# A change to a kernel

A Trainium2 kernel in raw Bass. Each change is traced through the code before it is run; then its result is given, and at the end why.

## The inputs

The reference program's inputs, by name, type and shape:

~~~text
x: float32 [64, 32, 128]
ctx_1024: float32 [64, 257, 128]
mask_Bx1xSxS2_bk1: bool [64, 1, 32, 257]
L0_xattn_Wk: float32 [128, 128]
L0_xattn_Wv: float32 [128, 128]
L0_xattn_bv: float32 [128]
L0_xattn_Wq: float32 [128, 128]
L0_xattn_bq: float32 [128]
L0_xattn_Wo: float32 [128, 128]
L0_xattn_bo: float32 [128]
L0_attn_w_in: float32 [256, 128]
L0_attn_b_in: float32 [256]
L0_attn_w_dt: float32 [128, 128]
L0_attn_b_dt: float32 [128]
L0_attn_A_log: float32 [128, 16]
L0_attn_w_B: float32 [16, 128]
L0_attn_b_B: float32 [16]
L0_attn_w_C: float32 [16, 128]
L0_attn_b_C: float32 [16]
L0_attn_D: float32 [128]
L0_attn_w_out: float32 [128, 128]
L0_attn_b_out: float32 [128]
L0_attn_gamma: float32 [128]
L0_attn_beta: float32 [128]
L0_ffn_w1: float32 [512, 128]
L0_ffn_conv_w: float32 [512, 1, 3]
L0_ffn_conv_b: float32 [512]
L0_ffn_w2: float32 [128, 512]
L1_xattn_w_q: float32 [128, 128]
L1_xattn_b_q: float32 [128]
L1_xattn_w_k: float32 [128, 128]
L1_xattn_b_k: float32 [128]
L1_xattn_w_v: float32 [128, 128]
L1_xattn_b_v: float32 [128]
L1_xattn_w_o: float32 [128, 128]
L1_xattn_b_o: float32 [128]
L1_attn_xp_mu: float32 [128]
L1_attn_xp_W1: float32 [160, 128]
L1_attn_xp_W2: float32 [128, 160]
L1_attn_x_bias: float32 [5, 128]
L1_attn_r_W: float32 [512, 128]
L1_attn_w_A: float32 [64, 128]
L1_attn_w_B: float32 [512, 64]
L1_attn_w_b: float32 [512]
L1_attn_k_W: float32 [512, 128]
L1_attn_v_W: float32 [128, 128]
L1_attn_g_A: float32 [64, 128]
L1_attn_g_B: float32 [128, 64]
L1_attn_g_b: float32 [128]
L1_attn_bonus: float32 [4, 128]
L1_attn_gn_w: float32 [128]
L1_attn_gn_b: float32 [128]
L1_attn_o_W: float32 [128, 128]
L1_ffn_router_w: float32 [128, 8]
L1_ffn_router_b: float32 [8]
L1_ffn_w1: float32 [8, 128, 1024]
L1_ffn_w2: float32 [8, 512, 128]
~~~

## The kernel

This version passes the check below. Parts that the changes do not touch are left out, as marked.

~~~python
from contextlib import ExitStack
import numpy as np
import concourse.bass as bass
from concourse import mybir
ALU = mybir.AluOpType
ACT = mybir.ActivationFunctionType
AX = mybir.AxisListType
F32 = mybir.dt.float32
BF16 = mybir.dt.bfloat16
U8 = mybir.dt.uint8
P = 128
B, S, D = 64, 32, 128
T = B * S
NT = T // P
CH = 512
NC = T // CH
TPC = CH // P
K2 = 257
K2P = 258
KW = 86
NSTATE = 16
HID = 512
NH, DK = 16, 8
RH = 4
NE = 8
EPS = 1e-5
MAGIC = 1.5 * 2.0 ** 23
NEG = -(2.0 ** 100)
WCOLS = [("wqT", 128), ("wk", 128), ("wvT", 128), ("woT", 128),
         ("winT", 256), ("wdtT", 128), ("wBT", 16), ("wCT", 16), ("woutT", 128),
         ("w1T", 512), ("w2T", 512),
         ("xq", 128), ("xk", 128), ("xv", 128), ("xo", 128),
         ("rW1T", 160), ("rW2Ta", 128), ("rW2Tb", 128), ("rrT", 512), ("rwAT", 64), ("rwBT", 512),
         ("rkT", 512), ("rvT", 128), ("rgAT", 64), ("rgBT", 128), ("roT", 128), ("router", 8)]
VCOLS = [("bq", 1), ("bv", 1), ("bin", 2), ("bdt", 1), ("alog", 16), ("Dskip", 1),
         ("convw", 12), ("convb", 4),
         ("xbq", 1), ("xbk", 1), ("xbv", 1),
         ("mu", 1), ("xbias", 5), ("wb", 4), ("gb", 1), ("bonus", 4), ("gnw", 1), ("gnb", 1)]
RCOLS = [("bo", 128), ("bout", 128), ("gamma", 128), ("beta", 128), ("xbo", 128),
         ("bB", 16), ("bC", 16), ("rb", 8)]
CCOLS = [("ident", 128), ("headsel", 128), ("heads", NH * 32), ("negsel", 128), ("levels", 5 * 64), ("expert", 9 * 128), ("evals", 8), ("ones", 32)]
def columns(cols):
    at, out = 0, {}
    for name, n in cols:
        out[name] = (at, n)
        at += n
    return out, at
WAT, WN = columns(WCOLS)
VAT, VN = columns(VCOLS)
RAT, RN = columns(RCOLS)
CAT, CN = columns(CCOLS)
LEVELS = [1, 2, 4, 8, 16]
# ... lines 53 to 68 left out
def build_program(nc, x_d, ctxn_d, ctxT_d, mask_d, w_d, v_d, r_d, c_d, we_d, out_d, stop="F"):
    with ExitStack() as ctx:
        def sb(name, shape, dt=F32):
            return ctx.enter_context(nc.sbuf_tensor(name, shape, dt))
        sems = {}
        def sem(name):
            if name not in sems:
                sems[name] = ctx.enter_context(nc.semaphore(name))
            return sems[name]
        psum = ctx.enter_context(nc.psum_tensor("psum", [P, 8 * CH], F32))
        bank = [psum[:, i * CH:(i + 1) * CH] for i in range(8)]
        def banks(i, n):
            return psum[:, i * CH:(i + n) * CH]
        W = sb("weights", [P, WN])
        V = sb("vectors", [P, VN])
        R = sb("rows", [P, RN])
        C = sb("constants", [P, CN])
# ... lines 86 to 94 left out
        AR = 28800
        arena = sb("arena", [P, AR])
        ring = sb("ring", [P, 4, 4 * 3 * D])
        RING_AT = AR - 4 * 4 * K2P
        ctxT_ring = [arena[:, RING_AT + j * 4 * K2P:RING_AT + (j + 1) * 4 * K2P] for j in range(4)]
        def w(name, lo=0, hi=None, rows=P):
            a, n = WAT[name]
            return W[0:rows, a + lo:a + (n if hi is None else hi)]
        def vec(name, j=0):
            return V[:, VAT[name][0] + j:VAT[name][0] + j + 1]
        def row(name):
            return R[:, RAT[name][0]:RAT[name][0] + RAT[name][1]]
        def const(name, lo=0, hi=None):
            a, n = CAT[name]
            return C[:, a + lo:a + (n if hi is None else hi)]
        ident = const("ident")
        class Room:
            def __init__(self, at=0):
                self.at = at
            def take(self, n, dt=F32):
                words = n if dt == F32 else (n + 1) // 2
                a = arena[:, self.at:self.at + words]
                self.at += words
                assert self.at <= AR, self.at
                return a if dt == F32 else a.bitcast(dt)
        chain = {"dve": 0, "act": 0, "pool": 0}
        def link(eng, name, ins):
            chain[name] += 1
            ins.then_inc(sem(name + "_chain"), 1)
            eng.wait_ge(sem(name + "_chain"), chain[name])
# ... lines 125 to 141 left out
        def ln_pool(pool, k):
            for c in range(NC):
                pool.wait_ge(sem("ln_var"), NC * k + c + 1)
                pool.tensor_tensor(ln_rstd[:, 4 * c:4 * c + 4], ln_var[:, 4 * c:4 * c + 4], neg_half[:, :],
                                   ALU.pow).then_inc(sem("ln_rstd"), 1)
        def ln_pe(pe, k, kt):
            for c in range(NC):
                pe.wait_ge(sem("ln_xn"), NC * k + c + 1)
                if c >= 2:
                    pe.wait_ge(sem("ln_T"), NC * kt + c - 1)
                for t in range(4):
                    ins = pe.transpose(bank[6 + c % 2][:, t * P:(t + 1) * P], xn_tok[:, 4 * c + t, :], ident)
                ins.then_inc(sem("ln_tr"), 1)
        def ln_act(act, kt):
            for c in range(NC):
                act.wait_ge(sem("ln_tr"), NC * kt + c + 1)
                act.activation(xnT[:, c * CH:(c + 1) * CH], bank[6 + c % 2][:, :], ACT.Copy)\
                   .then_inc(sem("ln_T"), 1)
        ra = Room()
        a_qT = ra.take(T)
        a_ctxn = [ring[:, j, :].rearrange("p (b k d) -> p b k d", b=4, k=3) for j in range(4)]
        a_ctxT = ctxT_ring
        a_qk = [ra.take(P) for _ in range(2)]
        a_nmax = [ra.take(1) for _ in range(2)]
# ... lines 166 to 172 left out
        def a_load(sp, j, g):
            sp.dma_start(a_ctxn[j][0:KW], ctxn_d[bass.ds(g, 1), :, :].rearrange("g p (b k d) -> p (g b) k d", b=4, k=3))\
              .then_inc(sem(f"a_ctx{j}"), 16)
            sp.dma_start(a_ctxT[j], ctxT_d[bass.ds(g, 1), :, :].rearrange("g p k -> p (g k)"))\
              .then_inc(sem(f"a_ctx{j}"), 16)
        def a_sp(sp):
            for j in range(4):
                a_load(sp, j, j)
            with sp.Fori(0, NT // 4 - 1) as r:
                i = r * 4
                for j in range(4):
                    sp.wait_ge(sem("a_pv"), i + j + 1)
                    a_load(sp, j, i + 4 + j)
        def a_pe(pe):
# ... lines 187 to 192 left out
            with pe.Fori(0, NT // 4) as r:
                i = r * 4
                for pair in (0, 2):
# ... lines 196 to 199 left out
                    for u in (0, 1):
# ... lines 201 to 203 left out
                        for b in range(4):
                            ins = pe.matmul(bank[u][32 * b:32 * b + 32, 0:K2], a_qk[u][:, 32 * b:32 * b + 32],
                                            a_ctxT[j][:, b * K2P:b * K2P + K2], start=True, stop=True)
                        ins.then_inc(sem("a_s"), 1)
                    for u in (0, 1):
# ... lines 209 to 229 left out
        def a_act(act):
            ln_act(act, 0)
            for c in range(NC):
                act.wait_ge(sem("a_qproj"), c + 1)
                act.activation(a_qT[:, c * CH:(c + 1) * CH], bank[c][:, :], ACT.Identity, bias=vec("bq"))\
                   .then_inc(sem("a_qT"), 1)
            with act.Fori(0, NT // 2) as r:
# ... lines 237 to 241 left out
                for u in (0, 1):
                    act.wait_ge(sem("a_max"), i + u + 1)
                    act.activation(a_p[u][:, 0:K2], bank[u][:, 0:K2], ACT.Exp, bias=a_nmax[u],
                                   accum_out=a_sum[u]).then_inc(sem("a_exp"), 1)
                for u in (0, 1):
# ... lines 247 to 249 left out
                for u in (0, 1):
                    act.wait_ge(sem("a_v"), i + u + 1)
                    act.activation(a_av[u], bank[6 + u][:, P:2 * P], ACT.Identity, bias=vec("bv"))\
                       .then_inc(sem("a_av"), 1)
        def a_pool(pool):
            ln_pool(pool, 0)
# ... lines 256 to 290 left out
        HT = T // 2
# ... lines 292 to 297 left out
        def steps(a):
            return a.rearrange("p (b s) -> p b s", s=S)
# ... lines 300 to 353 left out
        def b_act(act):
            ln_act(act, 1)
            for c in range(NC):
                act.wait_ge(sem("b_xsp"), c + 1)
                act.activation(b_xs[:, c * CH:(c + 1) * CH], bank[c], ACT.Identity, bias=vec("bin", 0))\
                   .then_inc(sem("b_xs"), 1)
                act.wait_ge(sem("b_zp"), c + 1)
                act.activation(b_z[:, c * CH:(c + 1) * CH], bank[4 + c % 2], ACT.Silu, bias=vec("bin", 1))\
                   .then_inc(sem("b_z"), 1)
            for c in range(NC):
                act.wait_ge(sem("b_relu"), c + 1)
                act.activation(b_t1[:, c * CH:(c + 1) * CH], bank[c], ACT.Abs, bias=vec("bdt"))\
                   .then_inc(sem("b_abs"), 1)
            act.activation(b_aexp, V[:, VAT["alog"][0]:VAT["alog"][0] + NSTATE], ACT.Exp)\
               .then_inc(sem("b_aexp"), 1)
            act.wait_ge(sem("b_abs"), NC)
            link(act, "act", act.activation(b_t2, b_t1, ACT.Exp, scale=-1.0))
            act.activation(b_t1, b_t2, ACT.Ln, bias=1.0).then_inc(sem("b_log1p"), 1)
            act.wait_ge(sem("b_dt"), 1)
            act.wait_ge(sem("b_azero"), 1)
# ... lines 374 to 378 left out
        def b_dve(dve):
# ... lines 380 to 383 left out
            for c in range(NC):
                dve.wait_ge(sem("b_dtp"), c + 1)
                dve.tensor_scalar(b_dt[:, c * CH:(c + 1) * CH], bank[c], vec("bdt"), 0.0, ALU.add, ALU.max)\
                   .then_inc(sem("b_relu"), 1)
            dve.wait_ge(sem("b_aexp"), 1)
# ... lines 389 to 391 left out
            dve.tensor_tensor(b_dtx, b_dt, b_xs, ALU.mult).then_inc(sem("b_dt"), 1)
            dve.tensor_scalar(b_y, b_xs, vec("Dskip"), None, ALU.mult).then_inc(sem("b_skip"), 1)
            dve.wait_ge(sem("b_dt"), 1)
            dve.wait_ge(sem("row_load"), 16)
# ... lines 396 to 460 left out
        def quant_scales(dve, at, n, which):
            m, s, d = c_m[:, at:at + n], c_s[:, at:at + n], c_dq[:, at:at + n]
            link(dve, "dve", dve.tensor_scalar(m, m, 1e-5, None, ALU.max))
            link(dve, "dve", dve.reciprocal(s, m))
            dve.tensor_scalar(d, m, 1.0 / 127.0, c_wmean[:, which:which + 1], ALU.mult, ALU.mult)
            link(dve, "dve", dve.tensor_scalar(s, s, 127.0, None, ALU.mult))
        def c_pool(pool):
            ln_pool(pool, 3)
        def c_dve(dve):
# ... lines 470 to 489 left out
                link(dve, "dve", dve.tensor_reduce(c_m[:, tiles], xn_tok[:, tiles, :], AX.X, ALU.max,
                                                   apply_absolute_value=True))
                quant_scales(dve, 4 * c, 4, 0)
                dve.nop().then_inc(sem("c_scale"), 1)
                for t in range(4 * c, 4 * c + 4):
                    ins = dve.tensor_scalar(c_qf[:, t, :], xn_tok[:, t, :], c_s[:, t:t + 1], MAGIC, ALU.mult, ALU.add)
                link(dve, "dve", ins)
                dve.tensor_scalar(c_q[:, tiles, :], c_qf[:, tiles, :], MAGIC, None, ALU.subtract)\
                   .then_inc(sem("c_q"), 1)
            def conv(j):
                for n, (tap, lo) in enumerate(((0, 0), (2, 2))):
                    dve.wait_ge(sem("c_mid"), j + 1)
                    if n:
                        dve.wait_ge(sem("c_left"), j + 1)
                    dve.scalar_tensor_tensor(out=steps(c_t[j % 2]), in0=c_hp[j % 2][:, :, lo:lo + S],
                                             scalar=vec("convw", 3 * j + tap), in1=steps(c_t[j % 2]),
                                             op0=ALU.mult, op1=ALU.add)\
                       .then_inc(sem("c_right" if n else "c_left"), 1)
            for j in range(4):
                for c in range(NC):
                    k = 4 * j + c
                    dve.wait_ge(sem("c_h"), k + 1)
                    dve.wait_ge(sem("c_R"), c + 1)
                    if j >= 2:
                        dve.wait_ge(sem("c_right"), j - 1)
                    dve.tensor_tensor(c_hp[j % 2][:, 16 * c:16 * c + 16, 1:S + 1], steps(bank[k % 4]),
                                      steps(c_R[:, c * CH:(c + 1) * CH]), ALU.mult).then_inc(sem("c_hp"), 1)
                if j >= 1:
                    conv(j - 1)
            conv(3)
            for g in range(NC):
                for t in range(4):
                    dve.wait_ge(sem("c_ht"), 4 * g + t + 1)
                    ins = dve.tensor_reduce(c_m[:, NT + 4 * g + t:NT + 4 * g + t + 1], bank[t], AX.X, ALU.max,
                                            apply_absolute_value=True)
                link(dve, "dve", ins)
                quant_scales(dve, NT + 4 * g, 4, 1)
                dve.nop().then_inc(sem("c_scale2"), 1)
                for t in range(4):
                    dve.wait_ge(sem("c_q2f"), 4 * g + t + 1)
                    if g >= 1:
                        dve.wait_ge(sem("c_q2t"), 4 * (g - 1) + t + 1)
                    dve.tensor_scalar(c_q2[t], c_q2f[t], MAGIC, None, ALU.subtract).then_inc(sem("c_q2"), 1)
                for t in range(4):
                    tt = 4 * g + t
                    dve.wait_ge(sem("c_o"), tt + 1)
                    ins = dve.scalar_tensor_tensor(out=x_tok[:, tt, :], in0=bank[6 + t % 2][:, 0:D],
                                                   scalar=c_dq[:, NT + tt:NT + tt + 1], in1=x_tok[:, tt, :],
                                                   op0=ALU.mult, op1=ALU.add)
                    ins.then_inc(sem("c_x"), 1)
                dve.wait_ge(sem("c_x"), 4 * g + 4)
                dve.nop().then_inc(sem("x_done"), 1)
        def c_pe(pe):
            pe.wait_ge(sem("c_wsum"), 1)
            pe.matmul(bank[0][:, 0:2], c_ones, c_wsum, start=True, stop=True).then_inc(sem("c_wtot"), 1)
            pe.wait_ge(sem("c_identb"), 1)
            for c in range(NC):
                pe.wait_ge(sem("c_scale"), c + 1)
                for t in range(4):
                    ins = pe.matmul(bank[4 + c % 2][:, t * P:(t + 1) * P],
                                    c_dq[:, 4 * c + t:4 * c + t + 1].broadcast_to([P, P]), ident,
                                    start=True, stop=True)
                ins.then_inc(sem("c_Rp"), 1)
                pe.wait_ge(sem("c_q"), c + 1)
                for t in range(4):
                    ins = pe.transpose(bank[6 + c % 2][:, t * 64:(t + 1) * 64].bitcast(BF16), c_q[:, 4 * c + t, :],
                                       c_identb)
                ins.then_inc(sem("c_qt"), 1)
                if c >= 1:
                    pe.wait_ge(sem("c_R"), c)
                    pe.wait_ge(sem("c_qT"), c)
            pe.wait_ge(sem("c_wq"), 2)
            for k in range(16):
                j, c = k // 4, k % 4
                pe.wait_ge(sem("c_qT"), c + 1)
                if k >= 4:
                    pe.wait_ge(sem("c_hp"), k - 3)
                pe.matmul(bank[k % 4], c_w1q[:, j * P:(j + 1) * P], c_qT[:, c * CH:(c + 1) * CH],
                          start=True, stop=True).then_inc(sem("c_h"), 1)
            pe.wait_ge(sem("c_hp"), 16)
            pe.wait_ge(sem("c_hs"), 4)
            def to_tokens(tt):
                for j in range(4):
                    ins = pe.transpose(bank[tt % 4][:, j * P:(j + 1) * P], c_hs[j][:, tt * P:(tt + 1) * P], ident)
                ins.then_inc(sem("c_ht"), 1)
            for tt in range(4):
                to_tokens(tt)
            for tt in range(NT):
                pe.wait_ge(sem("c_q2"), tt + 1)
                if tt >= 2:
                    pe.wait_ge(sem("c_q2T"), tt - 1)
                for j in range(4):
                    ins = pe.transpose(bank[4 + tt % 2][:, j * 64:(j + 1) * 64].bitcast(BF16),
                                       c_q2[tt % 4][:, j * P:(j + 1) * P], c_identb)
                ins.then_inc(sem("c_q2t"), 1)
                pe.wait_ge(sem("c_q2T"), tt + 1)
                if tt >= 2:
                    pe.wait_ge(sem("c_x"), tt - 1)
                for j in range(4):
                    ins = pe.matmul(bank[6 + tt % 2][:, 0:D], c_q2T[tt % 4][:, j, :], c_w2q[:, j * P:(j + 1) * P],
                                    start=(j == 0), stop=(j == 3))
                ins.then_inc(sem("c_o"), 1)
                if tt + 4 < NT:
                    to_tokens(tt + 4)
        def c_act(act):
            for c in range(NC):
                act.wait_ge(sem("c_Rp"), c + 1)
                act.activation(c_R[:, c * CH:(c + 1) * CH], bank[4 + c % 2], ACT.Copy).then_inc(sem("c_R"), 1)
                act.wait_ge(sem("c_qt"), c + 1)
                act.activation(c_qT[:, c * CH:(c + 1) * CH], bank[6 + c % 2][:, 0:CH // 2].bitcast(BF16), ACT.Copy)\
                   .then_inc(sem("c_qT"), 1)
            def silu(j):
                act.wait_ge(sem("c_right"), j + 1)
                act.activation(c_hs[j], c_t[j % 2], ACT.Silu).then_inc(sem("c_hs"), 1)
            for j in range(4):
                if j >= 2:
                    silu(j - 2)
                    act.wait_ge(sem("c_hs"), j - 1)
                act.wait_ge(sem("c_hp"), 4 * j + 4)
                act.activation(steps(c_t[j % 2]), c_hp[j % 2][:, :, 1:S + 1], ACT.Identity,
                               scale=vec("convw", 3 * j + 1), bias=vec("convb", j)).then_inc(sem("c_mid"), 1)
            silu(2)
            silu(3)
            for g in range(NC):
                act.wait_ge(sem("c_scale2"), g + 1)
                for t in range(4):
                    tt = 4 * g + t
                    if g >= 1:
                        act.wait_ge(sem("c_q2"), tt - 3)
                    act.activation(c_q2f[t], bank[t], ACT.Copy, scale=c_s[:, NT + tt:NT + tt + 1], bias=MAGIC)\
                       .then_inc(sem("c_q2f"), 1)
                for t in range(4):
                    tt = 4 * g + t
                    act.wait_ge(sem("c_q2t"), tt + 1)
                    act.activation(c_q2T[t], bank[4 + tt % 2][:, 0:CH // 2].bitcast(BF16)
                                   .rearrange("p (k n) -> p k n", k=4), ACT.Copy).then_inc(sem("c_q2T"), 1)
        rd = Room()
        d_qT, d_aT = rd.take(T), rd.take(T)
        d_qb = [rd.take(4 * P) for _ in range(2)]
        d_mb = [rd.take(K2 + 1, BF16) for _ in range(2)]
        d_neg = rd.take(P, BF16)
        d_kT = [rd.take(K2P) for _ in range(2)]
        d_v = [rd.take(3 * P).rearrange("p (k n) -> p k n", k=3) for _ in range(2)]
        d_p = [rd.take(4 * K2P).rearrange("p (c k) -> p c k", c=4) for _ in range(2)]
        d_nmax = [rd.take(4) for _ in range(2)]
        d_sum = [rd.take(4) for _ in range(2)]
        d_rs = [rd.take(4) for _ in range(2)]
        d_pT = [rd.take(4 * 3 * P).rearrange("p (c k n) -> p c k n", c=4, k=3) for _ in range(2)]
        d_tmp = rd.take(P)
        d_msk = [rd.take(68).bitcast(U8) for _ in range(4)]
        assert rd.at <= RING_AT
        STEPS = B // 4 - 1
        def d_load(sp, j, r):
            sp.dma_start(ctxT_ring[j][:, 0:K2P],
                         ctxT_d[bass.ds(r, 1), :, j * K2P:(j + 1) * K2P].rearrange("g p k -> p (g k)"))\
              .then_inc(sem(f"d_ctx{j}"), 16)
            for c in range(4):
                sp.dma_start(d_msk[j][32 * c:32 * c + 32, 0:K2],
                             mask_d[bass.ds(4 * r + j, 1), :, :].rearrange("g s k -> s (g k)"))\
                  .then_inc(sem(f"d_ctx{j}"), 16)
        def d_sp(sp):
            sp.wait_ge(sem("x_done"), 2 * NC)
            for j in range(4):
                d_load(sp, j, 0)
            with sp.Fori(0, STEPS) as r:
                for j in range(4):
                    sp.wait_ge(sem("d_vp"), r * 4 + j + 1)
                    sp.wait_ge(sem("d_mb"), r * 4 + j + 1)
                    d_load(sp, j, r + 1)
        def d_pool(pool):
            ln_pool(pool, 4)
            pool.wait_ge(sem("ln_xn"), 5 * NC)
            pool.tensor_tensor(x_tok[:, :, :], x_tok[:, :, :],
                               row("xbo").unsqueeze(1).broadcast_to([P, NT, D]), ALU.add)\
                .then_inc(sem("d_xbo"), 1)
            pool.wait_ge(sem("d_qT"), NC)
            def operands(b, j, r):
                pool.wait_ge(sem(f"d_ctx{j}"), r * 80 + 80)
                pool.tensor_tensor(d_qb[j % 2].rearrange("p (h s) -> p h s", h=NH),
                                   const("heads").rearrange("p (h s) -> p h s", h=NH),
                                   d_qT[:, bass.ds(b * S, S)].unsqueeze(1).broadcast_to([P, NH, S]),
                                   ALU.mult)
                pool.tensor_copy(d_mb[j % 2][:, 0:K2], d_msk[j][:, 0:K2]).then_inc(sem("d_mb"), 1)
            operands(0, 0, 0)
            operands(1, 1, 0)
            with pool.Fori(0, STEPS) as r:
                for j in range(4):
                    pool.wait_ge(sem("d_s"), r * 8 + 2 * j + 2)
                    operands(r * 4 + j + 2, (j + 2) % 4, r + (j + 2) // 4)
            for j in range(2):
                pool.wait_ge(sem("d_s"), STEPS * 8 + 2 * j + 2)
                operands(STEPS * 4 + j + 2, j + 2, STEPS)
        def d_pe(pe):
            ln_pe(pe, 4, 2)
            for c in range(NC):
                pe.wait_ge(sem("ln_T"), 2 * NC + c + 1)
                pe.matmul(bank[c], w("xq"), xnT[:, c * CH:(c + 1) * CH], start=True, stop=True)\
                  .then_inc(sem("d_qp"), 1)
            pe.wait_ge(sem("d_neg"), 1)
            pe.wait_ge(sem("d_qT"), NC)
            def project_k(b, j, r, first=False):
                pe.wait_ge(sem(f"d_ctx{j}"), r * 80 + 80)
                if not first:
                    pe.wait_ge(sem("d_v"), b)
                pe.matmul(bank[7][:, 0:K2P], w("xk"), ctxT_ring[j][:, 0:K2P], start=True, stop=True)\
                  .then_inc(sem("d_kp"), 1)
            def project_v(b, j):
                pe.wait_ge(sem("d_kT"), b + 1)
                for k in range(3):
                    ins = pe.matmul(bank[7][0:KW, k * P:(k + 1) * P], ctxT_ring[j][:, k * KW:(k + 1) * KW],
                                    w("xv"), start=True, stop=True)
                ins.then_inc(sem("d_vp"), 1)
            def scores(b, j, half, first=False):
                if half == 0:
                    pe.wait_ge(sem("d_mb"), b + 1)
                    pe.wait_ge(sem("d_kT"), b + 1)
                if not first:
                    pe.wait_ge(sem("d_exp"), b * 2 - 1 + half)
                for c in (2 * half, 2 * half + 1):
                    pe.matmul(bank[c][:, 0:K2], d_qb[j % 2][:, c * P:(c + 1) * P], d_kT[j % 2][:, 0:K2],
                              start=True, stop=False)
                    ins = pe.matmul(bank[c][:, 0:K2], d_neg, d_mb[j % 2][:, 0:K2], start=False, stop=True)
                ins.then_inc(sem("d_s"), 1)
            def transposed(b, j, c):
                if c % 2 == 0:
                    pe.wait_ge(sem("d_pn"), b * 2 + 1 + c // 2)
                if c >= 2:
                    pe.wait_ge(sem(("d_pTv", "d_pTa")[c % 2]), b * 2 + 1)
                for k in range(3):
                    ins = pe.transpose(bank[4 + c % 2][0:KW, k * P:(k + 1) * P],
                                       d_p[j % 2][:, c, k * KW:(k + 1) * KW], ident)
                ins.then_inc(sem("d_t"), 1)
            def averages(b, j):
                pe.wait_ge(sem("d_v"), b + 1)
                pe.wait_ge(sem("d_pTv"), b * 2 + 2)
                pe.wait_ge(sem("d_pTa"), b * 2 + 2)
                pe.wait_ge(sem("d_diag"), b + 1)
                for k in range(3):
                    for c in range(4):
                        ins = pe.matmul(bank[6][32 * c:32 * c + 32, 0:P], d_v[j % 2][0:KW, k, 32 * c:32 * c + 32],
                                        d_pT[j % 2][0:KW, c, k, :], start=(k == 0), stop=(k == 2))
                ins.then_inc(sem("d_pv"), 1)
            def step(b, j, r, left=3, first=False):
                n, jn = b + 1, (j + 1) % 4
                if left > 0:
                    scores(n, jn, 0)
                if not first:
                    averages(b - 1, j - 1)
                transposed(b, j, 0)
                transposed(b, j, 1)
                if left > 0:
                    scores(n, jn, 1)
                    project_v(n, jn)
                transposed(b, j, 2)
                transposed(b, j, 3)
                if left > 1:
                    project_k(b + 2, (j + 2) % 4, r + (j + 2) // 4)
            project_k(0, 0, 0, first=True)
            project_v(0, 0)
            scores(0, 0, 0, first=True)
            scores(0, 0, 1, first=True)
            project_k(1, 1, 0)
            step(0, 0, 0, first=True)
            with pe.Fori(0, STEPS) as r:
                for j in range(1, 5):
                    step(r * 4 + j, j, r)
            for j in range(1, 4):
                step(STEPS * 4 + j, j, STEPS, left=3 - j)
            averages(B - 1, 3)
            pe.wait_ge(sem("d_aT"), B)
            for c in range(NC):
                for t in range(4):
                    tt = 4 * c + t
                    ins = pe.matmul(bank[c][:, t * P:(t + 1) * P], d_aT[:, tt * P:(tt + 1) * P], w("xo"),
                                    start=True, stop=True)
                ins.then_inc(sem("d_out"), 1)
        def d_act(act):
            ln_act(act, 2)
            def keys(b, j):
                act.wait_ge(sem("d_kp"), b + 1)
                act.activation(d_kT[j % 2], bank[7][:, 0:K2P], ACT.Identity, bias=vec("xbk")).then_inc(sem("d_kT"), 1)
            def values(b, j):
                act.wait_ge(sem("d_vp"), b + 1)
                act.activation(d_v[j % 2][0:KW], bank[7][0:KW, 0:3 * P].rearrange("p (k n) -> p k n", k=3), ACT.Copy)\
                   .then_inc(sem("d_v"), 1)
            def exps(b, j, half):
                act.wait_ge(sem("d_max"), b * 2 + 1 + half)
                for c in (2 * half, 2 * half + 1):
                    ins = act.activation(d_p[j % 2][:, c, 0:K2], bank[c][:, 0:K2], ACT.Exp,
                                         bias=d_nmax[j % 2][:, c:c + 1], accum_out=d_sum[j % 2][:, c:c + 1])
                ins.then_inc(sem("d_exp"), 1)
            def out_of_bank_5(b, j, c):
                act.wait_ge(sem("d_t"), b * 4 + c + 1)
                act.activation(d_pT[j % 2][0:KW, c], bank[5][0:KW, 0:3 * P].rearrange("p (k n) -> p k n", k=3), ACT.Copy)\
                   .then_inc(sem("d_pTa"), 1)
            def step(b, j, left=3):
                jn = (j + 1) % 4
                if left > 0:
                    exps(b + 1, jn, 0)
                out_of_bank_5(b, j, 1)
                if left > 0:
                    exps(b + 1, jn, 1)
                    values(b + 1, jn)
                out_of_bank_5(b, j, 3)
                if left > 1:
                    keys(b + 2, (j + 2) % 4)
            keys(0, 0)
            values(0, 0)
            exps(0, 0, 0)
            exps(0, 0, 1)
            keys(1, 1)
            step(0, 0)
            with act.Fori(0, STEPS) as r:
                for j in range(1, 5):
                    step(r * 4 + j, j)
            for j in range(1, 4):
                step(STEPS * 4 + j, j, left=3 - j)
        def d_dve(dve):
            ln_dve(dve, 4, x_tok, lambda c: dve.wait_ge(sem("x_done"), NC + c + 1))
            dve.tensor_copy(d_neg, const("negsel")).then_inc(sem("d_neg"), 1)
            for u in range(2):
                ins = dve.memset(d_p[u][:, :, K2], 0.0)
            link(dve, "dve", ins)
            for c in range(NC):
                dve.wait_ge(sem("d_qp"), c + 1)
                dve.tensor_scalar(d_qT[:, c * CH:(c + 1) * CH], bank[c], vec("xbq"), float(DK) ** -0.5,
                                  ALU.add, ALU.mult).then_inc(sem("d_qT"), 1)
            def maxima(b, j, half):
                dve.wait_ge(sem("d_s"), b * 2 + 1 + half)
                cs = slice(2 * half, 2 * half + 2)
                dve.tensor_reduce(d_nmax[j % 2][:, cs],
                                  banks(2 * half, 2).rearrange("p (c k) -> p c k", c=2)[:, :, 0:K2],
                                  AX.X, ALU.max, negate=True).then_inc(sem("d_max"), 1)
            def normalised(b, j, half):
                cs = slice(2 * half, 2 * half + 2)
                dve.wait_ge(sem("d_exp"), b * 2 + 1 + half)
                dve.reciprocal(d_rs[j % 2][:, cs], d_sum[j % 2][:, cs]).then_inc(sem("d_rs"), 1)
                dve.wait_ge(sem("d_rs"), b * 2 + 1 + half)
                for c in (2 * half, 2 * half + 1):
                    ins = dve.tensor_scalar(d_p[j % 2][:, c, 0:K2], d_p[j % 2][:, c, 0:K2],
                                            d_rs[j % 2][:, c:c + 1], None, ALU.mult)
                ins.then_inc(sem("d_pn"), 1)
            def out_of_bank_4(b, j, c):
                dve.wait_ge(sem("d_t"), b * 4 + c + 1)
                dve.tensor_copy(d_pT[j % 2][0:KW, c], bank[4][0:KW, 0:3 * P].rearrange("p (k n) -> p k n", k=3))\
                   .then_inc(sem("d_pTv"), 1)
            def own_blocks(b):
                dve.wait_ge(sem("d_pv"), b + 1)
                dve.scalar_tensor_tensor(out=d_tmp, in0=bank[6][:, 0:P], scalar=vec("xbv"), in1=const("headsel"),
                                         op0=ALU.add, op1=ALU.mult).then_inc(sem("d_diag"), 1)
            def folded(b):
                dve.wait_ge(sem("d_diag"), b + 2)
                dve.tensor_reduce(d_aT[:, bass.ds(b * S, S)], d_tmp.rearrange("p (h s) -> p s h", h=4),
                                  AX.X, ALU.add).then_inc(sem("d_aT"), 1)
            def step(b, j, first=False, last=False):
                jn = (j + 1) % 4
                if not last:
                    maxima(b + 1, jn, 0)
                if not first:
                    own_blocks(b - 1)
                out_of_bank_4(b, j, 0)
                if not first:
                    folded(b - 1)
                if not last:
                    maxima(b + 1, jn, 1)
                    normalised(b + 1, jn, 0)
                out_of_bank_4(b, j, 2)
                if not last:
                    normalised(b + 1, jn, 1)
            dve.nop().then_inc(sem("d_diag"), 1)
            maxima(0, 0, 0)
            maxima(0, 0, 1)
            normalised(0, 0, 0)
            normalised(0, 0, 1)
            step(0, 0, first=True)
            with dve.Fori(0, STEPS) as r:
                for j in range(1, 5):
                    step(r * 4 + j, j)
            for j in range(1, 4):
                step(STEPS * 4 + j, j, last=(j == 3))
            own_blocks(B - 1)
            folded(B - 1)
            dve.wait_ge(sem("d_xbo"), 1)
            for c in range(NC):
                dve.wait_ge(sem("d_out"), c + 1)
                dve.tensor_tensor(x_tok[:, 4 * c:4 * c + 4, :], bank[c].rearrange("p (t d) -> p t d", d=D),
                                  x_tok[:, 4 * c:4 * c + 4, :], ALU.add).then_inc(sem("x_done"), 1)
        re_ = Room()
        e_r, e_k, e_e = (re_.take(RH * T) for _ in range(3))
        e_vT, e_sg = re_.take(T), re_.take(T)
        flat = ring[:, :, :].rearrange("p a b -> p (a b)")
        e_delta, e_xlA = flat[:, 0:T], flat[:, T:2 * T]
        e_xi = [flat[:, 2 * T + i * CH:2 * T + (i + 1) * CH] for i in range(2)]
        e_tan = [flat[0:64, 2 * T + (2 + i) * CH:2 * T + (3 + i) * CH] for i in range(2)]
        e_xlB = xn_tok[:, :, :].rearrange("p t d -> p (t d)")
        e_at = [flat[:, i * HT:(i + 1) * HT] for i in range(2)]
        e_vt = flat[:, T:2 * T]
        e_ruk = [e_xlB, flat[:, 2 * T:3 * T]]
        e_w = xnT[:, :]
        MIX = ("r", "w", "k", "v", "g")
        units = [(c, n) for c in range(NC) for n in range(5)]
        outs = []
        for q, (c, n) in enumerate(units):
            if MIX[n] == "r":
                outs += [(q, "r", h, "act") for h in range(RH)]
            elif MIX[n] == "k":
                outs += [(q, "k", h, "dve") for h in range(RH)]
            elif MIX[n] == "w":
                outs += [(q, "wA", 0, "act")] + [(q, "w", h, "act") for h in range(RH)]
            elif MIX[n] == "v":
                outs += [(q, "v", 0, "dve")]
            else:
                outs += [(q, "gA", 0, "act"), (q, "g", 0, "act")]
        out_count = []
        seen = {"act": 0, "dve": 0}
        for o in outs:
            seen[o[3]] += 1
            out_count.append((o[3], seen[o[3]]))
        tan_index = {}
        for q, kind, _, _ in outs:
            if kind in ("wA", "gA"):
                tan_index[q] = len(tan_index)
        def chunk(a, c):
            return a[:, c * CH:(c + 1) * CH]
        def head_chunk(a, h, c):
            return a[:, h * T + c * CH:h * T + (c + 1) * CH]
        def sides(a, n):
            return a.rearrange("p (b s n) -> p b s n", s=2, n=n)
        jobs = [(l, h) for l in range(len(LEVELS)) for h in range(RH)]
        def e_pool(pool):
            ln_pool(pool, 5)
            for l in range(len(LEVELS) - 1):
                n = LEVELS[l]
                for h in range(RH):
                    i = l * RH + h
                    k = sides(e_k[:, h * T:(h + 1) * T], n)
                    e = sides(e_e[:, h * T:(h + 1) * T], n)
                    pool.wait_ge(sem("e_a"), i + 1)
                    if l:
                        pool.wait_ge(sem("e_T"), i - RH + 1)
                        pool.wait_ge(sem("e_K"), i - RH + 1)
                    pool.tensor_tensor(k[:, :, 0, :], k[:, :, 0, :],
                                       e[:, :, 1, 0:1].broadcast_to([P, T // 2 // n, n]), ALU.mult)\
                        .then_inc(sem("e_K"), 1)
                    pool.wait_ge(sem("e_R"), i + 1)
                    pool.wait_ge(sem("e_K"), i + 1)
                    pool.tensor_tensor(e[:, :, 0, 0], e[:, :, 0, 0], e[:, :, 1, 0], ALU.mult)\
                        .then_inc(sem("e_T"), 1)
            ln_pool(pool, 6)
        def e_pe(pe):
            ln_pe(pe, 5, 3)
            o = [0]
            def product(lhsT, rhs, m=P):
                if o[0] >= 6:
                    e, n = out_count[o[0] - 6]
                    pe.wait_ge(sem("e_left_" + e), n)
                ins = pe.matmul(bank[2 + o[0] % 6][0:m, :], lhsT, rhs, start=True, stop=True)
                ins.then_inc(sem("e_out"), 1)
                o[0] += 1
# ... lines 949 to 957 left out
            def mixing(q):
                c, n = units[q]
                if q >= 2:
                    pe.wait_ge(sem("e_m"), q - 1)
                if n < 4:
                    rows = slice(32 * n, 32 * n + 32)
                    pe.matmul(bank[q % 2], W[rows, WAT["rW2Ta"][0]:WAT["rW2Ta"][0] + P], chunk(e_xlA, c)[rows, :],
                              start=True, stop=True).then_inc(sem("e_x5"), 1)
                else:
                    pe.matmul(bank[q % 2], w("rW2Tb", rows=32), chunk(e_xlB, c)[0:32, :],
                              start=True, stop=True).then_inc(sem("e_x5"), 1)
# ... lines 969 to 1003 left out
            for c in range(NC):
                pe.matmul(bank[4 + c], zeros[:, 0:P], zeros[:, :], start=True, stop=False, skip_group_check=True)
            pe.wait_ge(sem("e_dg"), 1)
            def decayed(m):
                l, h = jobs[m]
                if m >= 2:
                    pe.wait_ge(sem("e_at"), m - 1)
                if l:
                    pe.wait_ge(sem("e_K"), m - RH + 1)
                    pe.wait_ge(sem("e_R"), m - RH + 1)
                for g in range(NT):
                    tokens = slice(h * T + g * P, h * T + (g + 1) * P)
                    ins = pe.matmul(banks(2 * (m % 2), 2)[:, g * 64:(g + 1) * 64], e_k[:, tokens],
                                    sides(e_r[:, tokens], LEVELS[l])[:, :, 1, :], start=True, stop=True)
                ins.then_inc(sem("e_a"), 1)
            def outputs(m):
                l, h = jobs[m]
                pe.wait_ge(sem("e_at"), m + 1)
                for g in range(NT):
                    out = sides(banks(4, 4)[32 * h:32 * h + 32, g * P:(g + 1) * P], LEVELS[l])[:, :, 1, :]
                    ins = pe.matmul(out, e_vt[:, g * P + 32 * h:g * P + 32 * h + 32],
                                    e_at[m % 2][:, g * 64:(g + 1) * 64],
                                    start=False, stop=(l == len(LEVELS) - 1), skip_group_check=True)
                ins.then_inc(sem("e_o"), 1)
            for m in range(len(jobs)):
# ... lines 1029 to 1047 left out
        def e_act(act):
# ... lines 1049 to 1053 left out
            for o, (q, kind, h, e) in enumerate(outs):
# ... lines 1055 to 1063 left out
                elif kind == "w":
                    act.activation(head_chunk(e_e, h, c), src, ACT.Exp, bias=vec("wb", h))\
                       .then_inc(sem("e_left_act"), 1)
                else:
                    act.activation(chunk(e_sg, c), src, ACT.Identity, bias=vec("gb")).then_inc(sem("e_left_act"), 1)
            act.wait_ge(sem("e_left_act"), seen["act"])
            for h in range(RH):
# ... lines 1071 to 1075 left out
            for c in range(NC):
                act.wait_ge(sem("ln_tr"), 4 * NC + c + 1)
                act.activation(chunk(e_w, c), bank[6 + c % 2], ACT.Identity, scale=vec("gnw"), bias=vec("gnb"))\
                   .then_inc(sem("ln_T"), 1)
        def e_dve(dve):
# ... lines 1081 to 1086 left out
            for c in range(NC):
                if c >= 2:
                    dve.wait_ge(sem("e_xlp"), c - 1)
                dve.scalar_tensor_tensor(out=e_xi[c % 2], in0=chunk(e_delta, c), scalar=vec("mu"),
                                         in1=chunk(xnT, c), op0=ALU.mult, op1=ALU.add).then_inc(sem("e_xm"), 1)
            dve.wait_ge(sem("e_xlp"), NC)
            last_out = {q: o for o, (q, kind, _, _) in enumerate(outs) if kind not in ("w", "g")}
            def evacuate(q):
                for o, (q2, kind, h, e) in enumerate(outs):
                    if q2 != q or e != "dve":
                        continue
                    c = units[q][0]
                    dve.wait_ge(sem("e_out"), o + 1)
                    dst = head_chunk(e_k, h, c) if kind == "k" else chunk(e_vT, c)
                    dve.tensor_copy(dst, bank[2 + o % 6]).then_inc(sem("e_left_dve"), 1)
            for q, (c, n) in enumerate(units):
                dve.wait_ge(sem("e_x5"), q + 1)
                if q >= 2:
                    dve.wait_ge(sem("e_out"), last_out[q - 2] + 1)
                dve.scalar_tensor_tensor(out=e_xi[q % 2], in0=bank[q % 2], scalar=vec("xbias", n),
                                         in1=chunk(e_delta, c), op0=ALU.add, op1=ALU.mult).then_inc(sem("e_m"), 1)
                dve.wait_ge(sem("e_m"), q + 1)
# ... lines 1109 to 1115 left out
            for h in range(RH):
                if h >= 2:
                    dve.wait_ge(sem("e_diag"), h - 1)
                dve.scalar_tensor_tensor(out=e_ruk[h % 2], in0=e_r[:, h * T:(h + 1) * T], scalar=vec("bonus", h),
                                         in1=e_k[:, h * T:(h + 1) * T], op0=ALU.mult, op1=ALU.mult)\
                   .then_inc(sem("e_ruk"), 1)
# ... lines 1122 to 1164 left out
        JOBS = 5
        TURNS = NE // 2
        def over_experts(a):
            return a.unsqueeze(2).broadcast_to([P, NT, NE])
        def f_sp(sp):
            sp.wait_ge(sem("e_o"), len(LEVELS) * RH)
            for s in range(2):
                sp.dma_start(ring[:, s, :], we_d[s, :, :]).then_inc(sem(f"f_w{s}"), 16)
            with sp.Fori(0, TURNS - 1) as r:
                for s in range(2):
                    sp.wait_ge(sem("f_y"), r * 8 + 4 * s + 4)
                    sp.dma_start(ring[:, s, :], we_d[bass.ds(r * 2 + 2 + s, 1), :, :]
                                 .rearrange("e p n -> p (e n)")).then_inc(sem(f"f_w{s}"), 16)
        def f_pool(pool):
            ln_pool(pool, 7)
        def f_pe(pe):
# ... lines 1181 to 1188 left out
            for c in range(NC):
                pe.matmul(bank[4 + c], zeros[:, 0:P], zeros[:, :], start=True, stop=False, skip_group_check=True)
            pe.wait_ge(sem("f_ind"), 1)
            for tt in range(NT):
# ... lines 1193 to 1195 left out
            def token_mask(e, c, pair):
                pe.matmul(bank[2 * pair], f_sel[:, bass.ds(e * P, P)], chunk(f_indT, c), start=True, stop=True)\
                  .then_inc(sem("f_bc"), 1)
            def hidden(u, v, c, slot, j, pair):
                m = u * JOBS + 1 + j
                pe.wait_ge(sem("f_left"), m)
                weights = ring[:, slot, :]
                pe.matmul(bank[2 * pair], weights[:, j * P:(j + 1) * P], f_xe[v % 2], start=True, stop=True)\
                  .then_inc(sem("f_A"), 1)
                pe.matmul(bank[2 * pair + 1], weights[:, HID + j * P:HID + (j + 1) * P], f_xe[v % 2],
                          start=True, stop=True).then_inc(sem("f_G"), 1)
            def down(u, c, slot, j, last=False):
                pe.wait_ge(sem("f_left"), u * JOBS + 3 + j)
                for t in range(4):
                    ins = pe.matmul(bank[4 + c][:, t * P:(t + 1) * P], f_h[j][:, t * P:(t + 1) * P],
                                    ring[:, slot, 2 * HID + j * P:2 * HID + (j + 1) * P],
                                    start=False, stop=(j == 3), skip_group_check=True)
                if j == 3:
                    ins.then_inc(sem("f_y"), 1)
# ... lines 1215 to 1230 left out
        def f_act(act):
            ln_act(act, 5)
            act.wait_ge(sem("f_rel"), 1)
            act.activation(f_ex, f_lg, ACT.Exp).then_inc(sem("f_ex"), 1)
            with act.Fori(0, TURNS * 4) as r:
                for v in range(2):
                    for j in range(4):
                        act.wait_ge(sem("f_A"), r * 8 + 4 * v + j + 1)
                        act.activation(f_sa[j], bank[2 * ((v * JOBS + 1 + j) % 2)], ACT.Silu)\
                           .then_inc(sem("f_sa"), 1)
# ... lines 1241 to 1261 left out
            def tokens(count, c, v, pair):
                dve.wait_ge(sem("f_bc"), count)
                dve.tensor_tensor(f_xe[v % 2], bank[2 * pair], chunk(xnT, c), ALU.mult).then_inc(sem("f_left"), 1)
# ... lines 1265 to 1285 left out
        def run(eng, name):
            for s in stages:
                f = programs.get(f"{s.lower()}_{name}")
                if f is not None:
                    f(eng)
        block = ctx.enter_context(nc.Block())
        @block.sync
        def _(sp):
            sp.dma_start(x_tok[:, :, :], x_d.rearrange("(t p) d -> p t d", p=P)).then_inc(sem("x_load"), 16)
            sp.dma_start(C[:, :], c_d).then_inc(sem("c_load"), 16)
            sp.dma_start(V[:, :], v_d).then_inc(sem("w_load"), 16)
            sp.dma_start(R[:, :], r_d.broadcast_to([P, RN])).then_inc(sem("row_load"), 16)
            sp.dma_start(W[:, 0:512], w_d[:, 0:512]).then_inc(sem("w_load"), 16)
            sp.dma_start(W[:, 512:WN], w_d[:, 512:WN]).then_inc(sem("w_load"), 16)
            run(sp, "sp")
            sp.wait_ge(sem("a_x"), NT + 1)
            sp.wait_ge(sem("x_done"), NC * (len(stages) - 1))
            sp.dma_start(out_d.rearrange("(t p) d -> p t d", p=P), x_tok[:, :, :]).then_inc(sem("stored"), 16)
            sp.wait_ge(sem("stored"), 16)
        @block.tensor
        def _(pe):
            pe.wait_ge(sem("c_load"), 16)
            pe.wait_ge(sem("w_load"), 48)
            run(pe, "pe")
        @block.scalar
        def _(act):
            act.wait_ge(sem("w_load"), 48)
            run(act, "act")
        @block.vector
        def _(dve):
            dve.memset(neg_half[:, :], -0.5).then_inc(sem("half"), 1)
            run(dve, "dve")
        @block.gpsimd
        def _(pool):
            pool.wait_ge(sem("half"), 1)
            run(pool, "pool")
def packed(cols, rows, parts):
    at, n = columns(cols)
    out = np.zeros((rows, n), np.float32)
    for name, a in parts.items():
        lo, k = at[name]
        out[:a.shape[0], lo:lo + k] = a
    assert set(parts) == {c for c, _ in cols}
    return out
def arranged(i):
    g = {k: np.asarray(v) for k, v in i.items()}
    col = lambda a, n=1: a.reshape(n, P).T
    W = packed(WCOLS, P, {
# ... lines 1334 to 1336 left out
        "w1T": g["L0_ffn_w1"].T, "w2T": g["L0_ffn_w2"].T.reshape(4, P, D).transpose(1, 0, 2).reshape(P, 512),
        "xq": g["L1_xattn_w_q"], "xk": g["L1_xattn_w_k"], "xv": g["L1_xattn_w_v"], "xo": g["L1_xattn_w_o"],
        "rW1T": g["L1_attn_xp_W1"].T, "rW2Ta": g["L1_attn_xp_W2"].T[0:128], "rW2Tb": g["L1_attn_xp_W2"].T[128:160],
        "rrT": g["L1_attn_r_W"].T, "rwAT": g["L1_attn_w_A"].T, "rwBT": g["L1_attn_w_B"].T,
        "rkT": g["L1_attn_k_W"].T, "rvT": g["L1_attn_v_W"].T, "rgAT": g["L1_attn_g_A"].T,
        "rgBT": g["L1_attn_g_B"].T, "roT": g["L1_attn_o_W"].T, "router": g["L1_ffn_router_w"]})
    V = packed(VCOLS, P, {
# ... lines 1344 to 1346 left out
        "convb": col(g["L0_ffn_conv_b"], 4),
        "xbq": col(g["L1_xattn_b_q"]), "xbk": col(g["L1_xattn_b_k"]), "xbv": col(g["L1_xattn_b_v"]),
        "mu": col(g["L1_attn_xp_mu"]), "xbias": g["L1_attn_x_bias"].T, "wb": col(g["L1_attn_w_b"], 4),
        "gb": col(g["L1_attn_g_b"]), "bonus": g["L1_attn_bonus"].T, "gnw": col(g["L1_attn_gn_w"]),
        "gnb": col(g["L1_attn_gn_b"])})
    R = packed(RCOLS, 1, {n: g[k].reshape(1, -1) for n, k in (
# ... lines 1353 to 1355 left out
    ctxn[:, 0:K2] = g["ctx_1024"]
    ctxT = ctxn.reshape(NT, 4, K2P, D).transpose(0, 3, 1, 2).reshape(NT, D, 4 * K2P)
    ctxn = ctxn.reshape(NT, 4, 3, KW, D).transpose(0, 3, 1, 2, 4).reshape(NT, KW, 4 * 3 * D)
    return {
# ... lines 1360 to 1364 left out
def kernel(**inputs):
    import concourse.bacc as bacc
    from concourse.bass_utils import run_bass_kernel_spmd
    nc = bacc.Bacc("TRN2", target_bir_lowering=False, num_devices=1)
    arrays, args = {}, []
    for name, a in arranged(inputs).items():
        a = np.ascontiguousarray(a)
        arrays[f"in_{name}"] = a
        args.append(nc.dram_tensor(f"in_{name}", a.shape, mybir.dt.from_np(a.dtype), kind="ExternalInput").ap())
    args.append(nc.dram_tensor("out", (T, D), F32, kind="ExternalOutput").ap())
# ... lines 1375 to 1378 left out
~~~

## The check

Each version is built for the chip and then run in the instruction-level simulator with its race detector on. The run must end, and the outputs must be finite and agree with the reference within bounds. A version can fail by a data race, a semaphore race, a deadlock, NaN or inf, wrong values, a read of memory that it has not written, or a refusal by the build. The simulator fills memory that was never written with NaN and refuses most reads of bytes that still belong to an earlier tile. The race detector takes semaphore waits and drains, with what follows from them, as order. Queue order serves between TensorE's matmuls and transposes, except in the row-tile case below; on another engine it does not order a compute instruction's write after an earlier compute instruction's read, whatever the distance. It also counts as data races, when nothing orders them, two engines on one PSUM bank and 32-partition quadrant, reads included; two matmuls from different row tiles of one tiling mode into one bank and quadrant; and two Pool instructions in which different Q7 cores both read or both write the same 16 partitions, the cores being counted from each operand's start partition. A wait on an engine's compute instruction covers its earlier compute instructions. Most reads of SBUF or PSUM bytes last written under another tensor's name are refused, padding included.

## Change 1, to the kernel above

~~~diff
--- before.py
+++ after.py
@@ -637,6 +637,7 @@
         d_pT = [rd.take(4 * 3 * P).rearrange("p (c k n) -> p c k n", c=4, k=3) for _ in range(2)]
         d_tmp = rd.take(P)
         d_msk = [rd.take(68).bitcast(U8) for _ in range(4)]
+        d_keys = bank[6][:, P:P + K2P]
         assert rd.at <= RING_AT
         STEPS = B // 4 - 1
         def d_load(sp, j, r):
@@ -687,14 +688,13 @@
                   .then_inc(sem("d_qp"), 1)
             pe.wait_ge(sem("d_neg"), 1)
             pe.wait_ge(sem("d_qT"), NC)
-            def project_k(b, j, r, first=False):
+            def project_k(b, j, r):
                 pe.wait_ge(sem(f"d_ctx{j}"), r * 80 + 80)
+                pe.matmul(d_keys, w("xk"), ctxT_ring[j][:, 0:K2P], start=True, stop=True)\
+                  .then_inc(sem("d_kp"), 1)
+            def project_v(b, j, first=False):
                 if not first:
                     pe.wait_ge(sem("d_v"), b)
-                pe.matmul(bank[7][:, 0:K2P], w("xk"), ctxT_ring[j][:, 0:K2P], start=True, stop=True)\
-                  .then_inc(sem("d_kp"), 1)
-            def project_v(b, j):
-                pe.wait_ge(sem("d_kT"), b + 1)
                 for k in range(3):
                     ins = pe.matmul(bank[7][0:KW, k * P:(k + 1) * P], ctxT_ring[j][:, k * KW:(k + 1) * KW],
                                     w("xv"), start=True, stop=True)
@@ -737,15 +737,15 @@
                     averages(b - 1, j - 1)
                 transposed(b, j, 0)
                 transposed(b, j, 1)
+                if left > 1:
+                    project_k(b + 2, (j + 2) % 4, r + (j + 2) // 4)
                 if left > 0:
                     scores(n, jn, 1)
                     project_v(n, jn)
                 transposed(b, j, 2)
                 transposed(b, j, 3)
-                if left > 1:
-                    project_k(b + 2, (j + 2) % 4, r + (j + 2) // 4)
-            project_k(0, 0, 0, first=True)
-            project_v(0, 0)
+            project_k(0, 0, 0)
+            project_v(0, 0, first=True)
             scores(0, 0, 0, first=True)
             scores(0, 0, 1, first=True)
             project_k(1, 1, 0)
@@ -767,7 +767,7 @@
             ln_act(act, 2)
             def keys(b, j):
                 act.wait_ge(sem("d_kp"), b + 1)
-                act.activation(d_kT[j % 2], bank[7][:, 0:K2P], ACT.Identity, bias=vec("xbk")).then_inc(sem("d_kT"), 1)
+                act.activation(d_kT[j % 2], d_keys, ACT.Identity, bias=vec("xbk")).then_inc(sem("d_kT"), 1)
             def values(b, j):
                 act.wait_ge(sem("d_vp"), b + 1)
                 act.activation(d_v[j % 2][0:KW], bank[7][0:KW, 0:3 * P].rearrange("p (k n) -> p k n", k=3), ACT.Copy)\
@@ -787,12 +787,12 @@
                 if left > 0:
                     exps(b + 1, jn, 0)
                 out_of_bank_5(b, j, 1)
+                if left > 1:
+                    keys(b + 2, (j + 2) % 4)
                 if left > 0:
                     exps(b + 1, jn, 1)
                     values(b + 1, jn)
                 out_of_bank_5(b, j, 3)
-                if left > 1:
-                    keys(b + 2, (j + 2) % 4)
             keys(0, 0)
             values(0, 0)
             exps(0, 0, 0)
~~~

### Trace

1. The hunks, in order.
- `d_keys = bank[6][:, P:P + K2P]`: a new view of PSUM bank 6, columns 128..385, all 128 partitions.
- `project_k` loses `first` and the wait on `d_v`, and writes `d_keys` instead of bank 7. `project_v` gains the wait `d_v >= b` (skipped when `first`) and loses `d_kT >= b + 1`.
- PE `step`: `project_k(b + 2)` moves up to just after `transposed(b, j, 1)`; the prologue's `first=True` moves to `project_v(0, 0)`.
- ACT `keys` reads `d_keys` instead of `bank[7][:, 0:K2P]`.
- ACT `step`: `keys(b + 2)` moves up to just after `out_of_bank_5(b, j, 1)`.

2. Legality. The matmul output is 258 fp32 columns ending at column 386 of 512, inside one bank. ACT may read PSUM. `keys(b)` reads the same columns that `project_k(b)` wrote, behind `d_kp >= b + 1`; the count of `d_kp` increments is one per batch, as before.

3. Users of bank 6 in stage D.
- PE `averages(b)` writes `bank[6][32c:32c+32, 0:P]`, c = 0..3, all four quadrants, then increments `d_pv`.
- DVE `own_blocks(b)` reads `bank[6][:, 0:P]` after `d_pv >= b + 1` and increments `d_diag`. With the initial nop, `own_blocks(b)` brings `d_diag` to b + 2.
- New: PE `project_k` writes columns 128..385, and ACT `keys` reads them.
- Earlier, `ln_pe`/`ln_act` use banks 6 and 7. PE waits `ln_T >= 2 * NC + c + 1` up to c = 3 before `project_k(0)`, so those reads are finished.

The Trainium skill, "PSUM — Partial Sum Buffer", states that two engines on one bank and quadrant collide even at disjoint columns, reads against reads included. The check counts this as a data race. The columns being disjoint therefore settles nothing; each pair needs a wait.

4. Prologue. PE: `project_k(0)` (d_kp 1), `project_v(0)`, `scores(0,0)` with waits `d_mb >= 1` and `d_kT >= 1`, `scores(0,1)`, `project_k(1)`. The write by `project_k(1)` follows the read by `keys(0)` through `d_kT >= 1`. `project_v(0)` writes bank 7 without waiting on `d_ctx0` itself, but `project_k(0)` waited `d_ctx0 >= 80` just before on PE. Both are closed.

5. Step b = 0 (`first=True`). PE: `scores(1,0)` waits `d_kT >= 2`, so `keys(1)` is done; no `averages`; `transposed(0,0)`, `transposed(0,1)`; `project_k(2)` (d_kp 3). DVE `step(0, first=True)` runs no `own_blocks`. ACT: `exps(1,0)`, `out_of_bank_5(0,1)`, `keys(2)`. Only PE and ACT touch bank 6 here, ordered by `d_kT >= 2` and `d_kp >= 3`. `keys(2)` writes `d_kT[0]`, last read by `scores(0,1)`; `d_kp >= 3` comes from a later matmul, and a wait on an engine's compute instruction covers its earlier compute instructions. No fault in this trip.

6. Step b = 1 (r = 0, j = 1), PE in order:
- `scores(2,0)`: waits `d_mb >= 3`, `d_kT >= 3`, `d_exp >= 3`. `keys(2)` has finished, so `averages(0)` does not meet that ACT read.
- `averages(0)`: waits `d_v >= 1`, `d_pTv >= 2`, `d_pTa >= 2`, `d_diag >= 1`; `d_pv` goes to 1.
- `transposed(1,0)`: waits `d_pn >= 3`. `transposed(1,1)`: c is odd and below 2, no wait.
- `project_k(3, 3, 0)`: waits only `d_ctx3 >= 80`, then writes bank 6 on all 128 partitions.

DVE in step 1: `maxima(2,0)`, `own_blocks(0)` (waits `d_pv >= 1`, reads bank 6, `d_diag` to 2), `out_of_bank_4(1,0)`, `folded(0)`, and so on.

Is `project_k(3)` ordered against `own_blocks(0)`? `d_pn` counts: the prologue gives 1 and 2, step 0 gives `normalised(1,0)` = 3 and `normalised(1,1)` = 4. So `d_pn >= 3` is a DVE event of step 0, earlier than `own_blocks(0)`. `d_pTv >= 2` is `out_of_bank_4(0,2)`, also step 0. `d_exp >= 3` is `exps(1,0)`, behind `maxima(1,0)`, step 0 again. `d_mb >= 3` is Pool behind `d_s >= 2`, and `d_ctx3` is the first DMA load. No wait before `project_k(3)` reaches `own_blocks(0)`. In the other direction, `own_blocks(0)` waits `d_pv >= 1`, which `averages(0)` raises before `project_k(3)` is issued, so it does not follow that matmul. The first PE wait that covers `own_blocks(0)` is `d_pTv >= 3` in `transposed(1,2)`, after `project_k(3)`. The PE write to columns 128..385 and the DVE read of columns 0..127 share bank 6 and all quadrants with no order. Both are released by the same `averages(0)`, so they also overlap closely in time.

7. The ACT read in the same step. `keys(3)` waits `d_kp >= 4` and follows `exps(2,0)` (`d_max >= 5`, `maxima(2,0)`, the DVE instruction before `own_blocks(0)`) and `out_of_bank_5(1,1)` (`d_t >= 6`). None of these covers `own_blocks(0)`. ACT's read and DVE's read of bank 6 are a second unordered pair.

8. Middle and last trips. At b = 30: `averages(29)`, waits `d_pn >= 61` (`normalised(30,0)`, DVE step 29), then `project_k(32)` against `own_blocks(29)` in DVE step 30: the same gap. The tail runs b = 61, 62, 63 with `left` = 2, 1, 0; `project_k(63)` at b = 61 is the last, against `own_blocks(60)`. The pair exists for every b from 1 to 61.

9. Bank 7. It now holds only values. `project_v(n)` waits `d_v >= n`, the end of `values(n - 1)`; `values(n)` waits `d_vp >= n + 1`. For n = 1: `d_v >= 1`, raised in the ACT prologue. The dropped `d_kT` wait guarded the keys in bank 7, which are no longer there. The ring slot refill waits `d_vp >= r*4 + j + 1`, and `project_k(n)` precedes `project_v(n)` on PE, so it is covered.

10. `d_kT[j % 2]` at the earlier position. `keys(b + 2)` overwrites the buffer of batch b, read last by `scores(b,1)` in PE step b − 1, ahead of `project_k(b + 2)`; `d_kp >= b + 3` closes it. `scores(b + 1, 1)` reads the other buffer.

11. Written-bits. `project_k` has `start=True` and clears the bits of bank 6, but it is issued after the twelfth matmul of `averages` and TensorE matmuls complete in program order, per the Trainium skill, "TensorE: Matmul & The Clock Gate". Data stay; the next `averages` opens with `start=True`. No wrong sum arises.

12. Deadlock. `project_k(b + 2)` needs slot (j + 2) % 4 loaded, which needs `d_vp` and `d_mb` of batch b − 2, both raised in earlier steps (b = 2: `d_ctx0 >= 160`, behind `d_vp >= 1`, `d_mb >= 1`). `keys(b + 2)` needs `project_k(b + 2)`, behind `d_pn >= 2b + 1` and the waits of `averages(b - 1)`, all from the previous step of DVE and ACT. No cycle forms. `ln_dve` is left out and does not bear on these lines.

13. Weighing. Legality, bank 7, `d_kT` and progress all close. The first fault met is step 6: at b = 1, TensorE's write of `d_keys` and VectorE's read in `own_blocks(0)` fall on bank 6 in the same quadrants with no wait either way, on every schedule. ACT's `keys(3)` against the same read ranks second. The forecast is a data race of the PSUM bank-conflict kind.

Verdict before the run: it fails with a data race (chance of passing: 3 in 100).

### Result

The version failed with a data race.

~~~text
PsumBankConflict: PSUM bank conflict (core 0): DVE READ(psum) and the earlier PE WRITE(psum) both use PSUM bank 6, partitions 0-31, and nothing orders them: the earlier instruction is PE instruction #865 and engine DVE is only synchronized with PE instructions through #858.
Prior Instruction I-1193 :  PE Matmult wait:S[d_ctx3]>=R[PE_tmp_1190] out=[dt.float32@psum_set+3200:[[4096, 128], [1, 258]]] in=[dt.float32@arena_set+27768:[[28800, 128], [1, 258]], dt.float32@weights_set+2208:[[5064, 128], [1, 128]]] start_tensor_calc=True stop_tensor_calc=True tile_size=(128, 128) tile_position=(0, 0)  update:S[d_kp]++1
Current Instruction I-4846 : DVE TensorScalarPtr wait:S[d_pv]>=R[DVE_tmp_4843] out=[dt.float32@arena_set+11886:[[28800, 128], [1, 128]]] in=[dt.float32@psum_set+3072:[[4096, 128], [1, 128]], dt.float32@vectors_set+40:[[58, 128], [1, 1]], dt.float32@constants_set+128:[[2408, 128], [1, 128]]] op0=AluOpType.add reverse0=False op1=AluOpType.mult reverse1=False apply_transpose=False is_tensor_scalar_addr=False is_scalar_tensor_tensor=True is_tensor_tensor_scan=False negate_second_output=False  update:S[d_diag]++1
~~~

## Trying a fix

Step 6 found this. Offset 3200 with `d_ctx3` is `project_k(3)` writing `d_keys`, PE #865. Offset 3072 with `d_pv` is `own_blocks(0)`. The six transposes, #859 to #864, separate #865 from #858, the last matmul of `averages(0)`.

~~~diff
--- before.py
+++ after.py
@@ -739,4 +739,5 @@
                 transposed(b, j, 1)
                 if left > 1:
+                    pe.wait_ge(sem("d_diag"), b + 1)
                     project_k(b + 2, (j + 2) % 4, r + (j + 2) // 4)
                 if left > 0:
~~~

`own_blocks(b - 1)` raises `d_diag` to b + 1, so `project_k(b + 2)` now follows that read, and `keys(b + 2)` follows through `d_kp`. At b = 0 the nop meets the wait. The main risk is deadlock, but `own_blocks(b - 1)` needs only `averages(b - 1)`, `scores(b + 1, 0)` and earlier work, all issued before the wait. The next `averages(b)` follows `keys(b + 2)` through `d_kT`. A pass is likely. Chance of passing: 94 in 100.

The patched version passed the check.

The run confirms that the wait on `d_diag` removes the reported pair and that the program ends with right values in the simulator; it was not run on a chip. The wait sits where the write needs its order, so it cures the fault. The overlap of `project_k(b + 2)` with `own_blocks(b - 1)` that it takes away is the fault itself; later PE work queues behind that wait. The prologue calls need no such wait.

## Why change 1 failed

The Trainium skill, "PSUM — Partial Sum Buffer", gives the rule: two engines that access one bank and quadrant at the same time collide, even at disjoint columns. Before the change the keys were in bank 7, and in these steps bank 6 had only `averages` and `own_blocks`, ordered by `d_pv` and `d_diag`.

A chip would be harmed where the accesses overlap (not run): that page reports status 1004 and mostly wrong data for the reader.

The trace in hindsight. Step 6 decided it, with the rule from step 3, and both hold. One detail of step 12 is false: of the waits of `averages(b - 1)`, `d_v >= b` is raised by `values(b - 1)`, which ACT runs in step b − 2 (in the prologue for b = 1), not in the previous step. For b = 1, `d_diag >= 1` is likewise raised before step 0, by the initial nop. Both are only earlier, so the finding of no cycle stands.

Step 7's pair, ACT's `keys(3)` against the same DVE read, is not in the message, which names one conflict only. The code supports the pair, and the patched version closes it through `d_diag` and `d_kp`. Step 8's recurrence for b = 1 to 61 follows from the code; no run shows each trip. The remark in step 6 on close overlap in time is an inference that no run shows.

To carry over. When a change moves a PSUM region into free columns of a bank already in use, list every engine that touches that bank and quadrant. Find an order by waits, direct or through other instructions, for each pair of accesses by different engines, reads included, in one direction or the other, on every trip.
